# A change to a kernel

A Trainium2 kernel in raw Bass. Each change is traced through the code before it is run; then its result is given, and at the end why.

## The inputs

From the reference program:

~~~python
kernel_name = 'mk_flamingo_gated_d1_seqx_r4_6d3a7f'
~~~

The reference program's inputs, by name, type and shape:

~~~text
x: float32 [16, 128, 256]
ctx_1024: float32 [16, 128, 256]
g_xattn: float32 [1]
g_ffn: float32 [1]
L0_xattn_Wq: float32 [256, 256]
L0_xattn_Wk: float32 [256, 256]
L0_xattn_Wv: float32 [256, 256]
L0_xattn_Wo: float32 [256, 256]
L0_ffn_w1: float32 [1024, 256]
L0_ffn_conv_w: float32 [1024, 1, 3]
L0_ffn_conv_b: float32 [1024]
L0_ffn_w2: float32 [256, 1024]
~~~

## The kernel

This version passes the check below.

~~~python
from contextlib import ExitStack
import concourse.bass as bass
from concourse import mybir
F32 = mybir.dt.float32
F32R = mybir.dt.float32r
BF16 = mybir.dt.bfloat16
ALU = mybir.AluOpType
ACT = mybir.ActivationFunctionType
AX = mybir.AxisListType
P = 128
NB = 16
D = 256
KD = D // P
NH = 16
DH = D // NH
HID = 1024
NC_ = HID // P
NG = 4
GH = NH // NG
ROW = P // NG
VW = DH + 1
AVW = P
SB = 4
GT = SB * P
NGRP = NB // SB
F_LAG = SB + 2
F_STEP = NC_ // SB
EPS_LN = 1e-5
EPS_Q = 1e-5
QMAX = 127.0
WARM = 14
PIECES = 4
ROUND = 12582912.0
def wait(eng, sem, value):
    if isinstance(value, int) and value <= 0:
        return
    eng.wait_ge(sem, value)
def apart(eng, passed):
    eng.sem_inc(passed, 1)
def build(nc, x, ctxT, wqT, wkT, wvT, woT, w1T, w2T, cwb, gates, out):
    with ExitStack() as stack:
        def sb(name, shape, dt=F32):
            return stack.enter_context(nc.sbuf_tensor(name, shape, dt))
        def ps(name, cols):
            return stack.enter_context(nc.psum_tensor(name, [P, cols], F32))
        def sem(name):
            return stack.enter_context(nc.semaphore(name))
        ident = sb("ident", [P, P])
        ident16 = sb("ident16", [P, P], BF16)
        ones = sb("ones", [P, P])
        head_mask = sb("head_mask", [P, 2])
        shift_row = sb("shift_row", [P, 2])
        minus_half = sb("minus_half", [P, 1])
        minus_round = sb("minus_round", [P, 1])
        plus_round = sb("plus_round", [P, 1])
        wq = sb("wq", [P, KD * D])
        wk = sb("wk", [P, KD * D])
        wv = sb("wv", [P, KD * D])
        wo = sb("wo", [P, KD * D])
        w1f = sb("w1f", [P, KD * HID])
        w2f = sb("w2f", [P, NC_ * D])
        w1q = sb("w1q", [P, KD * HID], BF16)
        w2q = sb("w2q", [P, NC_ * D], BF16)
        conv = sb("conv", [P, 4 * NC_])
        gate_row = sb("gate_row", [1, 2])
        gate = sb("gate", [P, 2])
        abs_sum = sb("abs_sum", [P, 2])
        w_mean = sb("w_mean", [P, 2])
        w_scale = sb("w_scale", [P, 2])
        w_deq = sb("w_deq", [P, 2])
        xin = [sb(f"xin{i}", [P, D]) for i in range(2)]
        cin = [sb(f"cin{i}", [P, KD * P]) for i in range(2)]
        xres = sb("xres", [P, NB * D])
        stats1 = sb("stats1", [P, 6])
        mv1 = sb("mv1", [P, 2])
        var1 = sb("var1", [P, 1])
        rstd1 = sb("rstd1", [P, 1])
        xn = [sb(f"xn{i}", [P, D]) for i in range(2)]
        xnT = sb("xnT", [P, KD * P])
        QT = [sb(f"QT{i}", [P, KD * P]) for i in range(2)]
        KT = [sb(f"KT{i}", [P, KD * 2 * P]) for i in range(2)]
        Qs = sb("Qs", [P, KD * 2 * P])
        QTr = sb("QTr", [P, KD * P], F32R)
        KTr = sb("KTr", [P, KD * 2 * P], F32R)
        V = [sb(f"V{i}", [P, (NH - 1) * VW + AVW]) for i in range(2)]
        smax = sb("smax", [P, NH])
        negmax = sb("negmax", [P, KD * 2 * P])
        prob = [sb(f"prob{g}", [P, GH * P]) for g in range(NG)]
        rden = sb("rden", [P, NH])
        att = sb("att", [P, D])
        attT = sb("attT", [P, KD * P])
        stats2 = sb("stats2", [P, 6])
        mv2 = sb("mv2", [P, 2])
        var2 = sb("var2", [P, 1])
        rstd2 = sb("rstd2", [P, 1])
        xn2 = sb("xn2", [P, D])
        qa = sb("qa", [P, 4])
        xq = sb("xq", [P, D], BF16)
        deq_diag = sb("deq_diag", [P, P])
        xqT = sb("xqT", [P, KD * NB * P], BF16)
        deq = sb("deq", [P, NB * P])
        hid = [sb(f"hid{i}", [P, GT]) for i in range(2)]
        y = sb("y", [P, NGRP * NC_ * GT])
        z = [sb(f"z{i}", [P, HID]) for i in range(2)]
        zmax = [sb(f"zmax{i}", [P, 4]) for i in range(2)]
        zdeq = [sb(f"zdeq{i}", [P, 1]) for i in range(SB)]
        zq = [sb(f"zq{i}", [P, HID]) for i in range(2)]
        zqT = [sb(f"zqT{i}", [P, HID], BF16) for i in range(2)]
        ps_max2 = ps("ps_max2", 1024)
        ps_max = [ps_max2[:, 0:512], ps_max2[:, 512:1024]]
        ps_score = ps("ps_score", 1024)
        ps_proj = ps("ps_proj", 1024)
        ps_av = ps("ps_av", 512)
        ps_h = ps("ps_h", 512)
        ps_k, ps_v = ps_proj[:, 0:256], ps_proj[:, 256:512]
        ps_xT, ps_q = ps_proj[:, 512:768], ps_proj[:, 768:1024]
        ps_maxT = ps_score[:, 0:KD * 2 * P]
        shared = [ps_proj[:, 512:1024], ps_h[:, :]]
        ps_aT, ps_o = [b[:, 0:256] for b in shared], [b[:, 256:512] for b in shared]
        ps_xqT, ps_deq = [b[:, 0:128].bitcast(BF16) for b in shared], [b[:, 256:384] for b in shared]
        ps_setup = ps_proj[:, 0:4]
        ps_z, ps_zq = [ps_score, ps_max2], ps_proj
        ps_f = ps_av[:, 0:D]
        ident_zero, ident_done, ident16_done, const_done = (
            sem("ident_zero"), sem("ident_done"), sem("ident16_done"), sem("const_done"))
        shift_row_done, negmax_zero, v_ones = sem("shift_row_done"), sem("negmax_zero"), sem("v_ones")
        x_in = [sem(f"x_in{i}") for i in range(2)]
        c_in = [sem(f"c_in{i}") for i in range(2)]
        wk_in, wv_in, wq_in, wo_in = sem("wk_in"), sem("wv_in"), sem("wq_in"), sem("wo_in")
        small_in, gate_in, xres_in, w1_in, w2_in = (
            sem("small_in"), sem("gate_in"), sem("xres_in"), sem("w1_in"), sem("w2_in"))
        abs_done, sums_ready, gate_ready, gate_done = (
            sem("abs_done"), sem("sums_ready"), sem("gate_ready"), sem("gate_done"))
        mean_done, scale_done, deq_done, wq1_step, wq2_step = (
            sem("mean_done"), sem("scale_done"), sem("deq_done"), sem("wq1_step"), sem("wq2_step"))
        st1_done, mv1_done, var1_done, rstd1_done, xn_done = (
            sem("st1_done"), sem("mv1_done"), sem("var1_done"), sem("rstd1_done"), sem("xn_done"))
        xT_ready, xT_done, kv_ready, k_done, v_done, q_ready, q_done = (
            sem("xT_ready"), sem("xT_done"), sem("kv_ready"), sem("k_done"), sem("v_done"), sem("q_ready"), sem("q_done"))
        kr_done, qr_done, max_ready, max_done, neg_done, mT_ready, shift_done = (
            sem("kr_done"), sem("qr_done"), sem("max_ready"), sem("max_done"),
            sem("neg_done"), sem("mT_ready"), sem("shift_done"))
        score_ready, exp_done, av_ready, rden_done, att_done, aT_ready, aT_done, o_ready = (
            sem("score_ready"), sem("exp_done"), sem("av_ready"), sem("rden_done"), sem("att_done"),
            sem("aT_ready"), sem("aT_done"), sem("o_ready"))
        x1_done, st2_done, mv2_done, var2_done, rstd2_done, xn2_done, qa_step, round_done = (
            sem("x1_done"), sem("st2_done"), sem("mv2_done"), sem("var2_done"), sem("rstd2_done"),
            sem("xn2_done"), sem("qa_step"), sem("round_done"))
        diag_done, xq_ready, xq_done = sem("diag_done"), sem("xq_ready"), sem("xq_done")
        h_ready, raw_done, hid_done, tap1_done, tap0_done, conv_done, z_done = (
            sem("h_ready"), sem("raw_done"), sem("hid_done"), sem("tap1_done"), sem("tap0_done"), sem("conv_done"), sem("z_done"))
        zT_ready, zmax_step, zs_done, zdeq_done, zq_done, zqT_ready, zqT_done, f_ready, res_done = (
            sem("zT_ready"), sem("zmax_step"), sem("zs_done"), sem("zdeq_done"), sem("zq_done"),
            sem("zqT_ready"), sem("zqT_done"), sem("f_ready"), sem("res_done"))
        w1q_done, w2q_done, zqT_half = sem("w1q_done"), sem("w2q_done"), sem("zqT_half")
        gp_passed, dve_passed, act_passed = sem("gp_passed"), sem("dve_passed"), sem("act_passed")
        stored, const_ones, mask_done = sem("stored"), sem("const_ones"), sem("mask_done")
        block = stack.enter_context(nc.Block())
        def late_tiles(j, k):
            first = (None, (0, 1), (2, 4), (5, 7))[j]
            return () if first is None else range(first[k], (first + ((2, 5, 8)[j - 1],))[k + 1])
        def loads(b, p):
            return 8 * (b - p) + 16
        @block.sync
        def _(sp):
            def load_x(b, p):
                wait(sp, xn_done, b - 1)
                sp.dma_start(xin[p][:, :], x[bass.ds(b * P, P), :]).then_inc(x_in[p], 16)
            def load_c(b, p):
                wait(sp, kv_ready, b - 1)
                sp.dma_start(cin[p][:, :], ctxT[bass.ds(b * P, P), :]).then_inc(c_in[p], 16)
            tiled = "(k p) n -> p k n"
            def load_w(dst, src, k, done):
                sp.dma_start(dst[:, :].rearrange("p (k n) -> p k n", k=k), src.rearrange(tiled, p=P)).then_inc(done, 16)
            load_x(0, 0)
            load_c(0, 0)
            load_w(wk, wkT, KD, wk_in)
            load_w(wv, wvT, KD, wv_in)
            load_w(wq, wqT, KD, wq_in)
            load_x(1, 1)
            load_c(1, 1)
            sp.dma_start(gate_row[:, :], gates).then_inc(gate_in, 16)
            load_w(w1f, w1T, KD, w1_in)
            load_x(2, 0)
            load_w(w2f, w2T, NC_, w2_in)
            load_w(wo, woT, KD, wo_in)
            load_c(2, 0)
            load_x(3, 1)
            sp.dma_start(conv[:, :], cwb).then_inc(small_in, 16)
            sp.dma_start(xres[:, :].rearrange("p (b n) -> p b n", b=NB),
                         x.rearrange("(b p) n -> p b n", p=P)).then_inc(xres_in, 16)
            load_c(3, 1)
            with sp.Fori(4, NB - 1, 2) as i:
                for p in range(2):
                    load_x(i + p, p)
                    load_c(i + p, p)
            with sp.Fori(0, NB) as v:
                sp.wait_ge(res_done, v + 1)
                sp.dma_start(out[bass.ds(v * P, P), :], xres[:, bass.ds(v * D, D)]).then_inc(stored, 16)
            sp.wait_ge(stored, 16 * NB)
        @block.gpsimd
        def _(gp):
            gp.memset(ident[:, :], 0.0).then_inc(ident_zero, 1)
            gp.memset(minus_half[:, :], -0.5).then_inc(const_done, 1)
            gp.memset(minus_round[:, :], -ROUND).then_inc(const_done, 1)
            gp.memset(plus_round[:, :], ROUND).then_inc(const_done, 1)
            gp.wait_ge(ident_zero, 1)
            gp.affine_select(out=ident[:, :], in_=ident[:, :], compare_op=ALU.not_equal, fill=1.0, base=0,
                             pattern=[[-1, P]], channel_multiplier=1).then_inc(ident_done, 1)
            gp.wait_ge(const_done, 1)
            def inv_std(b, mv, var, rstd, mv_done, var_done, rstd_done):
                gp.wait_ge(mv_done, b + 1)
                apart(gp, gp_passed)
                gp.tensor_scalar(var[:, :], mv[:, 1:2], EPS_LN, None, ALU.add).then_inc(var_done, 1)
                gp.wait_ge(var_done, b + 1)
                gp.tensor_tensor(rstd[:, :], var[:, :], minus_half[:, :], ALU.pow).then_inc(rstd_done, 1)
            def inv_std1(b):
                inv_std(b, mv1, var1, rstd1, mv1_done, var1_done, rstd1_done)
            def inv_std2(b):
                inv_std(b, mv2, var2, rstd2, mv2_done, var2_done, rstd2_done)
            def dequantise(G, c):
                gp.wait_ge(raw_done, NC_ * G + c + 2)
                gp.wait_ge(conv_done, NC_ * G + c + 1)
                apart(gp, gp_passed)
                gp.tensor_tensor(hid[c % 2][:, :], y[:, bass.ds((G * NC_ + c) * GT, GT)], deq[:, bass.ds(G * GT, GT)],
                                 ALU.mult).then_inc(hid_done, 1)
            def step(b, ln=True, c=True, tiles=()):
                if ln:
                    inv_std1(b + 2)
                for tile in tiles[:F_STEP]:
                    dequantise(*tile)
                if c:
                    inv_std2(b - 1)
                for tile in tiles[F_STEP:]:
                    dequantise(*tile)
            inv_std1(0)
            inv_std1(1)
            step(0, c=False)
            for b in range(1, F_LAG):
                step(b)
            with gp.Fori(0, NGRP - 2) as G:
                for q in range(SB):
                    step(SB * G + F_LAG + q, tiles=[(G, F_STEP * q + i) for i in range(F_STEP)])
            for q in range(2):
                step(NB - 2 + q, ln=False, tiles=[(NGRP - 2, 2 * F_STEP * q + i) for i in range(2 * F_STEP)])
            inv_std2(NB - 1)
            for c in range(NC_):
                dequantise(NGRP - 1, c)
        @block.tensor
        def _(pe):
            def x_transpose(b, p):
                pe.wait_ge(xn_done, b + 1)
                wait(pe, q_done, b)
                wait(pe, x1_done, b - 2)
                wait(pe, xq_done, b - 3)
                for t in range(KD):
                    mm = pe.transpose(ps_xT[:, t * P:(t + 1) * P], xn[p][:, t * P:(t + 1) * P], ident[:, :])
                mm.then_inc(xT_ready, 1)
            def project_k(b, p):
                pe.wait_ge(c_in[p], loads(b, p))
                wait(pe, v_done, b)
                for t in range(KD):
                    for k in range(KD):
                        pe.matmul(ps_k[:, t * P:(t + 1) * P], wk[:, k * D + t * P:k * D + (t + 1) * P],
                                  cin[p][:, k * P:(k + 1) * P], start=(k == 0), stop=(k == KD - 1))
            def project_v(b, p):
                for k in range(KD):
                    mm = pe.matmul(ps_v, cin[p][:, k * P:(k + 1) * P], wv[:, k * D:(k + 1) * D],
                                   start=(k == 0), stop=(k == KD - 1))
                mm.then_inc(kv_ready, 1)
            def project_q(b):
                pe.wait_ge(xT_done, b + 1)
                for t in range(KD):
                    for k in range(KD):
                        mm = pe.matmul(ps_q[:, t * P:(t + 1) * P], wq[:, k * D + t * P:k * D + (t + 1) * P],
                                       xnT[:, k * P:(k + 1) * P], start=(k == 0), stop=(k == KD - 1))
                mm.then_inc(q_ready, 1)
            def row_scores(b, g):
                pe.wait_ge(kr_done, b + 1)
                pe.wait_ge(qr_done, b + 1)
                wait(pe, max_done, NG * b + g - 1)
                rows = slice(g * ROW, (g + 1) * ROW)
                for t in range(KD):
                    mm = pe.matmul(ps_max[g % 2][:, t * 2 * P:(t + 1) * 2 * P], QTr[rows, t * P:(t + 1) * P],
                                   KTr[rows, t * 2 * P:(t + 1) * 2 * P], start=True, stop=True)
                mm.then_inc(max_ready, 1)
            def max_transpose(b):
                pe.wait_ge(neg_done, b + 1)
                wait(pe, exp_done, NG * b - 1)
                for j in range(KD * 2):
                    mm = pe.transpose(ps_maxT[:, j * P:(j + 1) * P], negmax[:, j * P:(j + 1) * P], ident[:, :])
                mm.then_inc(mT_ready, 1)
            def scores(b, p, g):
                pe.wait_ge(k_done, b + 1)
                pe.wait_ge(shift_done, b + 1)
                wait(pe, exp_done, NG * b + g - 1)
                rows = slice(g * ROW, (g + 1) * ROW)
                for j in range(GH):
                    mm = pe.matmul(ps_score[:, (g % 2) * 512 + j * P:(g % 2) * 512 + (j + 1) * P],
                                   KT[p][rows, j * P:(j + 1) * P], Qs[rows, j * P:(j + 1) * P], start=True, stop=True)
                mm.then_inc(score_ready, 1)
            def weigh(b, p, g):
                pe.wait_ge(exp_done, NG * b + g + 1)
                if g == 0:
                    pe.wait_ge(v_done, b + 1)
                    wait(pe, att_done, b)
                for j in range(GH):
                    h = GH * g + j
                    mm = pe.matmul(ps_av[:, h * VW:h * VW + AVW], prob[g][:, j * P:(j + 1) * P],
                                   V[p][:, h * VW:h * VW + AVW], start=True, stop=True)
                mm.then_inc(av_ready, 1)
            def att_transpose(b, late=0):
                pe.wait_ge(att_done, b + 1)
                if late:
                    pe.wait_ge(raw_done, 1 + NC_ * (NGRP - 1))
                elif isinstance(b, int) and b + 3 > NB:
                    pe.wait_ge(xq_done, b - 1)
                else:
                    pe.wait_ge(q_done, b + 3)
                for t in range(KD):
                    mm = pe.transpose(ps_aT[late][:, t * P:(t + 1) * P], att[:, t * P:(t + 1) * P], ident[:, :])
                mm.then_inc(aT_ready, 1)
            def project_out(b, late=0):
                pe.wait_ge(aT_done, b + 1)
                for t in range(KD):
                    mm = pe.matmul(ps_o[late], attT[:, t * P:(t + 1) * P], wo[:, t * D:(t + 1) * D],
                                   start=(t == 0), stop=(t == KD - 1))
                mm.then_inc(o_ready, 1)
            def int_transpose(b, late=0):
                pe.wait_ge(diag_done, b + 1)
                pe.wait_ge(x1_done, min(b + 2, NB) if isinstance(b, int) else b + 2)
                if late:
                    wait(pe, xq_done, b)
                for k in range(KD):
                    pe.transpose(ps_xqT[late][:, k * P:(k + 1) * P], xq[:, k * P:(k + 1) * P], ident16[:, :])
                pe.matmul(ps_deq[late], ones[:, :], deq_diag[:, :], start=True, stop=True).then_inc(xq_ready, 1)
            def step(b, p, a=True, proj=True, c=True, d=True, extra=lambda k: None):
                n, np_ = b + 1, 1 - p
                if a and proj:
                    x_transpose(n, np_)
                    project_k(n, np_)
                    project_v(n, np_)
                max_transpose(b)
                extra(0)
                if a and proj:
                    project_q(n)
                scores(b, p, 0)
                if c:
                    att_transpose(b - 1)
                scores(b, p, 1)
                weigh(b, p, 0)
                if a:
                    row_scores(n, 0)
                if c:
                    project_out(b - 1)
                extra(1)
                scores(b, p, 2)
                weigh(b, p, 1)
                if a:
                    row_scores(n, 1)
                extra(2)
                scores(b, p, 3)
                if d:
                    int_transpose(b - 2)
                weigh(b, p, 2)
                if a:
                    row_scores(n, 2)
                extra(3)
                if a:
                    row_scores(n, 3)
                weigh(b, p, 3)
            def hidden(G, c):
                pe.wait_ge(raw_done, 1 + NC_ * G + c)
                pe.wait_ge(xq_done, SB * (G + 1))
                for k in range(KD):
                    mm = pe.matmul(ps_h[:, :], w1q[:, k * HID + c * P:k * HID + (c + 1) * P],
                                   xqT[:, bass.ds(k * NB * P + G * GT, GT)],
                                   start=(k == 0), stop=(k == KD - 1))
                mm.then_inc(h_ready, 1)
            def tiles(G, quarter, n=F_STEP):
                def place(k):
                    for i in range(n):
                        if i == k:
                            hidden(G, n * quarter + i)
                return place
            pe.wait_ge(ident_done, 1)
            for i in range(WARM):
                pe.matmul(ps_av[:, 0:P], ident[:, :], ident[:, :], start=True, stop=True)
            x_transpose(0, 0)
            pe.wait_ge(wk_in, 16)
            project_k(0, 0)
            pe.wait_ge(wv_in, 16)
            project_v(0, 0)
            pe.wait_ge(wq_in, 16)
            project_q(0)
            project_k(1, 1)
            x_transpose(1, 1)
            row_scores(0, 0)
            project_v(1, 1)
            row_scores(0, 1)
            project_q(1)
            row_scores(0, 2)
            row_scores(0, 3)
            pe.wait_ge(gate_in, 16)
            pe.wait_ge(const_ones, 1)
            pe.wait_ge(v_done, 2)
            pe.matmul(ps_setup[:, 0:2], ones[0:1, :], gate_row[:, :], start=True, stop=True)
            pe.wait_ge(abs_done, 1)
            pe.matmul(ps_setup[:, 2:4], ones[:, :], abs_sum[:, :], start=True, stop=True).then_inc(sums_ready, 1)
            pe.wait_ge(ident16_done, 1)
            pe.wait_ge(v_ones, 2)
            step(0, 0, proj=False, c=False, d=False)
            pe.wait_ge(wo_in, 16)
            pe.wait_ge(gate_done, 1)
            pe.wait_ge(mean_done, 1)
            step(1, 1, d=False)
            for b in range(2, F_LAG):
                step(b, b % 2)
            pe.wait_ge(w1q_done, PIECES)
            with pe.Fori(0, NGRP - 2) as G:
                for q in range(SB):
                    step(SB * G + F_LAG + q, q % 2, extra=tiles(G, q))
            for q in range(2):
                step(NB - 2 + q, q, a=(q == 0), extra=tiles(NGRP - 2, q, 2 * F_STEP))
            def z_transpose(G, j):
                pe.wait_ge(z_done, SB * G + j + 1)
                for c in range(NC_):
                    mm = pe.transpose(ps_z[j % 2][:, c * P:(c + 1) * P], z[j % 2][:, c * P:(c + 1) * P], ident[:, :])
                mm.then_inc(zT_ready, 1)
            def zq_transpose(G, j):
                pe.wait_ge(zq_done, SB * G + j + 1)
                for c in range(NC_):
                    mm = pe.transpose(ps_zq[:, c * P:(c + 1) * P], zq[j % 2][:, c * P:(c + 1) * P], ident[:, :])
                mm.then_inc(zqT_ready, 1)
            def project_down(v, j):
                wait(pe, res_done, v)
                pe.wait_ge(zqT_done, v + 1)
                pe.wait_ge(zqT_half, v + 1)
                for c in range(NC_):
                    mm = pe.matmul(ps_f, zqT[j % 2][:, c * P:(c + 1) * P], w2q[:, c * D:(c + 1) * D],
                                   start=(c == 0), stop=(c == NC_ - 1))
                mm.then_inc(f_ready, 1)
            def slots(G, first=False, last=False, extra=lambda j, k: None):
                for j in range(SB):
                    if j + 1 < SB:
                        z_transpose(G, j + 1)
                    elif not last:
                        z_transpose(G + 1, 0)
                    extra(j, 0)
                    if j > 0 or not first:
                        project_down(SB * G + j - 1, (j - 1) % 2)
                    extra(j, 1)
                    zq_transpose(G, j)
            def last_work(j, k):
                if (j, k) == (1, 0):
                    int_transpose(NB - 1, 1)
                for c in late_tiles(j, k):
                    hidden(NGRP - 1, c)
            att_transpose(NB - 1, 1)
            project_out(NB - 1, 1)
            pe.wait_ge(xq_done, NB - 2)
            pe.wait_ge(w2q_done, PIECES)
            z_transpose(0, 0)
            int_transpose(NB - 2, 1)
            slots(0, first=True, extra=last_work)
            with pe.Fori(1, NGRP - 1) as G:
                slots(G)
            slots(NGRP - 1, last=True)
            project_down(NB - 1, 1)
        @block.scalar
        def _(act):
            def x_copy(b):
                act.wait_ge(xT_ready, b + 1)
                act.activation(xnT[:, :], ps_xT, ACT.Copy).then_inc(xT_done, 1)
            def k_copy(b, p):
                act.wait_ge(kv_ready, b + 1)
                wait(act, score_ready, NG * (b - 1))
                for dst, bias, done in ((KT[p], shift_row, k_done), (KTr, None, kr_done)):
                    if dst is KTr:
                        wait(act, max_ready, NG * b)
                    for e in range(2):
                        ac = act.activation(dst[:, :].rearrange("p (t e k) -> p t e k", t=KD, e=2)[:, :, e, :],
                                            ps_k.rearrange("p (t k) -> p t k", t=KD),
                                            ACT.Identity if bias is not None else ACT.Copy,
                                            bias=bias[:, e:e + 1] if bias is not None else 0.0,
                                            scale=head_mask[:, e:e + 1])
                    ac.then_inc(done, 1)
            def v_copy(b, p):
                wait(act, av_ready, NG * (b - 1))
                act.activation(V[p][:, 0:NH * VW].rearrange("p (h w) -> p h w", w=VW)[:, :, 0:DH],
                               ps_v.rearrange("p (h w) -> p h w", w=DH), ACT.Copy).then_inc(v_done, 1)
            def q_copy(b, p):
                act.wait_ge(q_ready, b + 1)
                wait(act, shift_done, b - 1)
                act.activation(QTr[:, :], ps_q, ACT.Copy).then_inc(qr_done, 1)
                act.activation(QT[p][:, :], ps_q, ACT.Copy).then_inc(q_done, 1)
            def exponent(b, g):
                act.wait_ge(score_ready, NG * b + g + 1)
                wait(act, av_ready, NG * (b - 1) + g + 1)
                act.activation(prob[g][:, :], ps_score[:, (g % 2) * 512:(g % 2 + 1) * 512], ACT.Exp,
                               scale=DH ** -0.5).then_inc(exp_done, 1)
            def att_copy(b, late=0):
                act.wait_ge(aT_ready, b + 1)
                wait(act, o_ready, b)
                act.activation(attT[:, :], ps_aT[late], ACT.Copy).then_inc(aT_done, 1)
            def int_copy(b, late=0):
                act.wait_ge(xq_ready, b + 1)
                apart(act, act_passed)
                act.activation(xqT[:, :].rearrange("p (k n) -> p k n", n=NB * P)[:, :, bass.ds(b * P, P)],
                               ps_xqT[late].rearrange("p (k n) -> p k n", n=P), ACT.Copy)
                act.activation(deq[:, bass.ds(b * P, P)], ps_deq[late], ACT.Copy).then_inc(xq_done, 1)
            def step(b, p, a=True, proj=True, c=True, d=True, extra=lambda k: None):
                n, np_ = b + 1, 1 - p
                if a and proj:
                    x_copy(n)
                    k_copy(n, np_)
                    q_copy(n, np_)
                extra(0)
                exponent(b, 0)
                if a and proj:
                    v_copy(n, np_)
                if c:
                    att_copy(b - 1)
                exponent(b, 1)
                extra(1)
                exponent(b, 2)
                extra(2)
                exponent(b, 3)
                if d:
                    int_copy(b - 2)
                extra(3)
                extra(4)
            def raw_copy(G, c):
                act.wait_ge(h_ready, NC_ * G + c + 1)
                apart(act, act_passed)
                act.activation(y[:, bass.ds((G * NC_ + c) * GT, GT)], ps_h[:, :], ACT.Copy).then_inc(raw_done, 1)
            def middle_tap(G, c):
                act.wait_ge(hid_done, NC_ * G + c + 1)
                apart(act, act_passed)
                act.activation(y[:, bass.ds((G * NC_ + c) * GT, GT)], hid[c % 2][:, :], ACT.Identity,
                               bias=conv[:, 4 * c + 3:4 * c + 4],
                               scale=conv[:, 4 * c + 1:4 * c + 2]).then_inc(tap1_done, 1)
            def tiles(G, quarter, n=F_STEP):
                def place(k):
                    if 0 < k <= n and (n == F_STEP or quarter == 0 or k < n):
                        middle_tap(G, n * quarter + k - 1)
                    if k < n:
                        raw_copy(G, n * quarter + k)
                return place
            x_copy(0)
            act.wait_ge(mask_done, 1)
            act.wait_ge(v_ones, 2)
            act.wait_ge(shift_row_done, 1)
            k_copy(0, 0)
            v_copy(0, 0)
            q_copy(0, 0)
            act.wait_ge(w1_in, 16)
            act.activation(y[:, 0:KD * HID], w1f[:, :], ACT.Abs, accum_out=abs_sum[:, 0:1])
            x_copy(1)
            k_copy(1, 1)
            v_copy(1, 1)
            q_copy(1, 1)
            act.wait_ge(w2_in, 16)
            act.activation(y[:, KD * HID:2 * KD * HID], w2f[:, :], ACT.Abs,
                           accum_out=abs_sum[:, 1:2]).then_inc(abs_done, 1)
            act.wait_ge(sums_ready, 1)
            act.activation(gate[:, :], ps_setup[:, 0:2], ACT.Tanh).then_inc(gate_done, 1)
            step(0, 0, proj=False, c=False, d=False)
            step(1, 1, d=False)
            for b in range(2, F_LAG):
                step(b, b % 2)
            act.wait_ge(small_in, 16)
            with act.Fori(0, NGRP - 2) as G:
                for q in range(SB):
                    step(SB * G + F_LAG + q, q % 2, extra=tiles(G, q))
            for q in range(2):
                step(NB - 2 + q, q, a=(q == 0), extra=tiles(NGRP - 2, q, 2 * F_STEP))
            def silu(G, j):
                act.wait_ge(conv_done, NC_ * (G + 1) + 2)
                apart(act, act_passed)
                act.activation(z[j % 2][:, :].rearrange("p (c n) -> p c n", n=P),
                               y[:, bass.ds(G * NC_ * GT, NC_ * GT)].rearrange("p (c s n) -> p s c n", c=NC_, n=P)[:, j],
                               ACT.Silu).then_inc(z_done, 1)
            def quantise(G, j):
                act.wait_ge(zs_done, SB * G + j + 1)
                act.activation(zq[j % 2][:, :], ps_z[j % 2][:, :], ACT.Identity, bias=plus_round[:, :],
                               scale=zmax[j % 2][:, 2:3]).then_inc(zq_done, 1)
            def quantised_copy(G, j):
                act.wait_ge(zqT_ready, SB * G + j + 1)
                act.activation(zqT[j % 2][:, 0:HID // 2], ps_zq[:, 0:HID // 2], ACT.Identity,
                               bias=minus_round[:, :]).then_inc(zqT_done, 1)
            def slots(G, last=False, extra=lambda j, k: None):
                for j in range(SB):
                    extra(j, 0)
                    quantise(G, j)
                    extra(j, 1)
                    if j + 2 < SB:
                        silu(G, j + 2)
                    elif not last:
                        silu(G + 1, j + 2 - SB)
                    quantised_copy(G, j)
            def last_work(j, k):
                if (j, k) == (1, 0):
                    int_copy(NB - 1, 1)
                for c in late_tiles(j, k):
                    raw_copy(NGRP - 1, c)
                    if c > 0:
                        middle_tap(NGRP - 1, c - 1)
                if (j, k) == (SB - 1, 1):
                    middle_tap(NGRP - 1, NC_ - 1)
            att_copy(NB - 1, 1)
            silu(0, 0)
            middle_tap(NGRP - 2, NC_ - 1)
            silu(0, 1)
            int_copy(NB - 2, 1)
            act.wait_ge(const_done, 3)
            slots(0, extra=last_work)
            with act.Fori(1, NGRP - 1) as G:
                slots(G)
            slots(NGRP - 1, last=True)
        @block.vector
        def _(dve):
            def at(b):
                return xres[:, bass.ds(b * D, D)]
            def norm_stats1(b, p):
                dve.wait_ge(x_in[p], loads(b, p))
                dve.bn_stats(stats1[:, :], xin[p][:, :]).then_inc(st1_done, 1)
                dve.wait_ge(st1_done, b + 1)
                apart(dve, dve_passed)
                dve.bn_aggr(mv1[:, :], stats1[:, :]).then_inc(mv1_done, 1)
            def norm1(b, p):
                dve.wait_ge(rstd1_done, b + 1)
                wait(dve, xT_ready, b - 1)
                dve.tensor_scalar(xn[p][:, :], xin[p][:, :], mv1[:, 0:1], rstd1[:, :],
                                  ALU.subtract, ALU.mult).then_inc(xn_done, 1)
            def row_max(b, g):
                dve.wait_ge(max_ready, NG * b + g + 1)
                dve.tensor_reduce(smax[:, g * GH:(g + 1) * GH],
                                  ps_max[g % 2].rearrange("p (j k) -> p j k", j=GH),
                                  AX.X, ALU.max).then_inc(max_done, 1)
            def negate_max(b):
                cols = negmax[:, :].rearrange("p (t e g f d) -> p t e g f d", t=KD, e=2, g=NG, f=2)
                sm = smax[:, :].rearrange("p (g t e) -> p t e g", g=NG, t=KD)
                dve.wait_ge(max_done, NG * (b + 1))
                wait(dve, mT_ready, b)
                for e in range(2):
                    ins = dve.tensor_scalar(cols[:, :, e, :, 1 - e, 0], sm[:, :, e, :], -1.0, None, ALU.mult)
                ins.then_inc(neg_done, 1)
            def shift_q(b, p):
                dve.wait_ge(mT_ready, b + 1)
                dve.wait_ge(q_done, b + 1)
                for e in range(2):
                    qs, mT = (a.rearrange("p (t e q) -> p t e q", t=KD, e=2)[:, :, e, :] for a in (Qs[:, :], ps_maxT))
                    ins = dve.scalar_tensor_tensor(qs, QT[p][:, :].rearrange("p (t q) -> p t q", t=KD),
                                                   head_mask[:, e:e + 1], mT, ALU.mult, ALU.add)
                ins.then_inc(shift_done, 1)
            def normalise(b):
                av = ps_av[:, 0:NH * VW].rearrange("p (h w) -> p h w", w=VW)
                dve.wait_ge(av_ready, NG * (b + 1))
                dve.reciprocal(rden[:, :].unsqueeze(2), av[:, :, DH:VW]).then_inc(rden_done, 1)
                dve.wait_ge(rden_done, b + 1)
                wait(dve, aT_ready, b)
                dve.tensor_tensor(att[:, :].rearrange("p (h w) -> p h w", w=DH), av[:, :, 0:DH],
                                  rden[:, :].unsqueeze(2).broadcast_to([P, NH, DH]), ALU.mult).then_inc(att_done, 1)
            def residual1(b, late=0):
                dve.wait_ge(o_ready, b + 1)
                dve.scalar_tensor_tensor(at(b), ps_o[late], gate[:, 0:1], at(b), ALU.mult, ALU.add).then_inc(x1_done, 1)
                dve.wait_ge(x1_done, b + 1)
                apart(dve, dve_passed)
                dve.bn_stats(stats2[:, :], at(b)).then_inc(st2_done, 1)
                dve.wait_ge(st2_done, b + 1)
                apart(dve, dve_passed)
                dve.bn_aggr(mv2[:, :], stats2[:, :]).then_inc(mv2_done, 1)
            def quantise1(b):
                dve.wait_ge(rstd2_done, b + 1)
                dve.tensor_scalar(xn2[:, :], at(b), mv2[:, 0:1], rstd2[:, :],
                                  ALU.subtract, ALU.mult).then_inc(xn2_done, 1)
                dve.wait_ge(xn2_done, b + 1)
                dve.tensor_reduce(qa[:, 0:1], xn2[:, :], AX.X, ALU.max,
                                  apply_absolute_value=True).then_inc(qa_step, 1)
                dve.wait_ge(qa_step, 3 * b + 1)
                dve.tensor_scalar(qa[:, 1:2], qa[:, 0:1], EPS_Q, 1.0 / QMAX, ALU.max, ALU.mult).then_inc(qa_step, 1)
                dve.wait_ge(qa_step, 3 * b + 2)
                dve.tensor_scalar(qa[:, 3:4], qa[:, 1:2], w_mean[:, 0:1], None, ALU.mult)
                dve.reciprocal(qa[:, 2:3], qa[:, 1:2]).then_inc(qa_step, 1)
                dve.wait_ge(qa_step, 3 * b + 3)
                dve.tensor_scalar(xn2[:, :], xn2[:, :], qa[:, 2:3], ROUND, ALU.mult, ALU.add).then_inc(round_done, 1)
                wait(dve, xq_ready, b)
                dve.tensor_scalar(deq_diag[:, :], ident[:, :], qa[:, 3:4], None, ALU.mult)
                dve.wait_ge(round_done, b + 1)
                dve.tensor_scalar(xq[:, :], xn2[:, :], ROUND, None, ALU.subtract).then_inc(diag_done, 1)
            def step(b, p, a=True, ln=True, c=True, d=True, extra=lambda k: None):
                n = b + 1
                if ln:
                    norm_stats1(b + 2, p)
                shift_q(b, p)
                if d:
                    quantise1(b - 2)
                if ln:
                    norm1(b + 2, p)
                extra(0)
                if a:
                    row_max(n, 0)
                if c:
                    residual1(b - 1)
                extra(1)
                if a:
                    row_max(n, 1)
                extra(2)
                extra(3)
                if a:
                    row_max(n, 2)
                    row_max(n, 3)
                    negate_max(n)
                normalise(b)
                extra(4)
            def outer_taps(G, cs):
                h3 = [hid[c % 2][:, :].rearrange("p (s n) -> p s n", n=P) for c in cs]
                y3 = [y[:, bass.ds((G * NC_ + c) * GT, GT)].rearrange("p (s n) -> p s n", n=P) for c in cs]
                for h, o, c in zip(h3, y3, cs):
                    dve.wait_ge(tap1_done, NC_ * G + c + 1)
                    dve.scalar_tensor_tensor(o[:, :, 1:P], h[:, :, 0:P - 1], conv[:, 4 * c:4 * c + 1], o[:, :, 1:P],
                                             ALU.mult, ALU.add).then_inc(tap0_done, 1)
                for h, o, c in zip(h3, y3, cs):
                    dve.wait_ge(tap0_done, NC_ * G + c + 1)
                    dve.scalar_tensor_tensor(o[:, :, 0:P - 1], h[:, :, 1:P], conv[:, 4 * c + 2:4 * c + 3],
                                             o[:, :, 0:P - 1], ALU.mult, ALU.add).then_inc(conv_done, 1)
            def tiles(G, quarter, n=F_STEP):
                first, half = n * quarter, n // 2
                taps = {k: [] for k in range(SB + 1)}
                for i in range(half):
                    taps[i + 2].append(first + i)
                    if quarter > 0:
                        taps[i].append(first - half + i)
                if n == F_STEP and quarter == SB - 1:
                    taps[3].append(first + 1)
                def place(k):
                    if taps[k]:
                        outer_taps(G, taps[k])
                return place
            def ternary(k, wf, wt, i, step_done, done):
                if k == PIECES:
                    return
                n = KD * HID // PIECES
                wf, wt = wf[:, k * n:(k + 1) * n], wt[:, k * n:(k + 1) * n]
                dve.wait_ge(scale_done, 1)
                dve.tensor_scalar(wf, wf, w_scale[:, i:i + 1], 1.0, ALU.mult, ALU.min).then_inc(step_done, 1)
                dve.wait_ge(step_done, 2 * k + 1)
                dve.tensor_scalar(wf, wf, -1.0, ROUND, ALU.max, ALU.add).then_inc(step_done, 1)
                dve.wait_ge(step_done, 2 * k + 2)
                dve.tensor_scalar(wt, wf, ROUND, None, ALU.subtract).then_inc(done, 1)
            norm_stats1(0, 0)
            norm1(0, 0)
            norm_stats1(1, 1)
            norm1(1, 1)
            dve.memset(ones[:, :], 1.0).then_inc(const_ones, 1)
            dve.memset(negmax[:, :], 0.0).then_inc(negmax_zero, 1)
            for i in range(2):
                dve.memset(V[i][:, NH * VW:], 0.0)
                dve.memset(V[i][:, 0:NH * VW].rearrange("p (h w) -> p h w", w=VW)[:, :, DH:VW], 1.0).then_inc(v_ones, 1)
            for i in range(2):
                dve.memset(hid[i][:, 0:1], 0.0).then_inc(conv_done, 1)
            dve.memset(hid[0][:, 1:2], 0.0).then_inc(raw_done, 1)
            dve.wait_ge(ident_done, 1)
            dve.tensor_copy(ident16[:, :], ident[:, :]).then_inc(ident16_done, 1)
            dve.tensor_reduce(head_mask[:, :], ident[:, :].rearrange("p (g e d) -> p e g d", e=2, d=DH),
                              AX.XY, ALU.add).then_inc(mask_done, 1)
            for e in range(2):
                ins = dve.tensor_reduce(shift_row[:, e:e + 1],
                                        ident[:, :].rearrange("p (g f d) -> p g f d", g=NG, f=2)[:, :, 1 - e, 0],
                                        AX.X, ALU.add)
            ins.then_inc(shift_row_done, 1)
            for g in range(NG):
                row_max(0, g)
            dve.wait_ge(negmax_zero, 1)
            negate_max(0)
            step(0, 0, c=False, d=False)
            dve.wait_ge(sums_ready, 1)
            dve.tensor_scalar(w_mean[:, :], ps_setup[:, 2:4], 1.0 / (HID * D), EPS_Q,
                              ALU.mult, ALU.max).then_inc(mean_done, 1)
            dve.wait_ge(mean_done, 1)
            dve.wait_ge(gate_done, 1)
            dve.reciprocal(w_scale[:, :], w_mean[:, :]).then_inc(scale_done, 1)
            dve.tensor_scalar(w_deq[:, 0:1], w_mean[:, 1:2], gate[:, 1:2], None, ALU.mult).then_inc(deq_done, 1)
            dve.wait_ge(xres_in, 16)
            step(1, 1, d=False)
            step(2, 0, extra=lambda k: ternary(k, w1f, w1q, 0, wq1_step, w1q_done))
            step(3, 1, extra=lambda k: ternary(k, w2f, w2q, 1, wq2_step, w2q_done))
            step(4, 0)
            step(5, 1)
            dve.wait_ge(small_in, 16)
            with dve.Fori(0, NGRP - 2) as G:
                for q in range(SB):
                    step(SB * G + F_LAG + q, q % 2, extra=tiles(G, q))
            for q in range(2):
                step(NB - 2 + q, q, a=(q == 0), ln=False, extra=tiles(NGRP - 2, q, 2 * F_STEP))
            def token_scale(G, j):
                v = SB * G + j
                m = zmax[j % 2]
                dve.wait_ge(zT_ready, v + 1)
                dve.tensor_reduce(m[:, 0:1], ps_z[j % 2][:, :], AX.X, ALU.max,
                                  apply_absolute_value=True).then_inc(zmax_step, 1)
                dve.wait_ge(zmax_step, 2 * v + 1)
                dve.tensor_scalar(m[:, 1:2], m[:, 0:1], EPS_Q, 1.0 / QMAX, ALU.max, ALU.mult).then_inc(zmax_step, 1)
                dve.wait_ge(zmax_step, 2 * v + 2)
                dve.reciprocal(m[:, 2:3], m[:, 1:2]).then_inc(zs_done, 1)
                dve.tensor_scalar(zdeq[j][:, :], m[:, 1:2], w_deq[:, 0:1], None, ALU.mult).then_inc(zdeq_done, 1)
            def residual2(v, j):
                dve.wait_ge(f_ready, v + 1)
                dve.wait_ge(zdeq_done, v + 1)
                dve.scalar_tensor_tensor(at(v), ps_f, zdeq[j][:, :], at(v),
                                         ALU.mult, ALU.add).then_inc(res_done, 1)
            def quantised_copy(G, j):
                dve.wait_ge(zqT_ready, SB * G + j + 1)
                dve.tensor_scalar(zqT[j % 2][:, HID // 2:HID], ps_zq[:, HID // 2:HID], ROUND, None,
                                  ALU.subtract).then_inc(zqT_half, 1)
            def slots(G, first=False, last=False, extra=lambda j, k: None):
                for j in range(SB):
                    if j + 1 < SB:
                        token_scale(G, j + 1)
                    elif not last:
                        token_scale(G + 1, 0)
                    extra(j, 0)
                    if j > 0 or not first:
                        residual2(SB * G + j - 1, (j - 1) % SB)
                    extra(j, 1)
                    quantised_copy(G, j)
            def last_work(j, k):
                if (j, k) == (0, 0):
                    outer_taps(NGRP - 2, [NC_ - 1])
                for c in late_tiles(j, k):
                    if c > 0:
                        outer_taps(NGRP - 1, [c - 1])
                if (j, k) == (SB - 1, 1):
                    outer_taps(NGRP - 1, [NC_ - 1])
            quantise1(NB - 2)
            outer_taps(NGRP - 2, [NC_ - 2])
            residual1(NB - 1, 1)
            dve.wait_ge(deq_done, 1)
            token_scale(0, 0)
            quantise1(NB - 1)
            slots(0, first=True, extra=last_work)
            with dve.Fori(1, NGRP - 1) as G:
                slots(G)
            slots(NGRP - 1, last=True)
            residual2(NB - 1, SB - 1)
def kernel(x, ctx_1024, g_xattn, g_ffn, L0_xattn_Wq, L0_xattn_Wk, L0_xattn_Wv, L0_xattn_Wo,
           L0_ffn_w1, L0_ffn_conv_w, L0_ffn_conv_b, L0_ffn_w2):
    import numpy as np
    import concourse.bacc as bacc
    from concourse.bass_utils import run_bass_kernel_spmd
    ctx = np.asarray(ctx_1024).reshape(NB, P, KD, P).transpose(0, 3, 2, 1)
    taps = np.asarray(L0_ffn_conv_w).reshape(NC_, P, 3).transpose(1, 0, 2)
    bias = np.asarray(L0_ffn_conv_b).reshape(NC_, P, 1).transpose(1, 0, 2)
    def heads(w):
        return np.asarray(w).reshape(KD, NG, 2, DH, D).transpose(1, 0, 2, 3, 4).reshape(D, D)
    arrays = {
        "x": np.asarray(x).reshape(NB * P, D),
        "ctxT": ctx.reshape(NB * P, KD * P),
        "wqT": np.asarray(L0_xattn_Wq).T,
        "wkT": np.asarray(L0_xattn_Wk).T,
        "wvT": heads(L0_xattn_Wv).T,
        "woT": heads(np.asarray(L0_xattn_Wo).T),
        "w1T": np.asarray(L0_ffn_w1).T,
        "w2T": np.asarray(L0_ffn_w2).T,
        "cwb": np.concatenate([taps, bias], axis=2).reshape(P, 4 * NC_),
        "gates": np.concatenate([np.asarray(g_xattn), np.asarray(g_ffn)]).reshape(1, 2),
    }
    arrays = {k: np.ascontiguousarray(v) for k, v in arrays.items()}
    nc = bacc.Bacc("TRN2", target_bir_lowering=False, num_devices=1)
    aps = [nc.dram_tensor(k, v.shape, F32, kind="ExternalInput").ap() for k, v in arrays.items()]
    out = nc.dram_tensor("out", (NB * P, D), F32, kind="ExternalOutput").ap()
    build(nc, *aps, out)
    r = run_bass_kernel_spmd(nc, [arrays], core_ids=[0])
    return r.results[0]["out"].reshape(NB, P, D)
~~~

## The check

Each version is built for the chip and then run in the instruction-level simulator with its race detector on. The run must end, and the outputs must be finite and agree with the reference within bounds. A version can fail by a data race, a semaphore race, a deadlock, NaN or inf, wrong values, a read of memory that it has not written, or a refusal by the build. The simulator fills memory that was never written with NaN and refuses most reads of bytes that still belong to an earlier tile.

## Change 1, to the kernel above

~~~diff
--- before.py
+++ after.py
@@ -118,7 +118,7 @@
         shared = [ps_proj[:, 512:1024], ps_h[:, :]]
         ps_aT, ps_o = [b[:, 0:256] for b in shared], [b[:, 256:512] for b in shared]
         ps_xqT, ps_deq = [b[:, 0:128].bitcast(BF16) for b in shared], [b[:, 256:384] for b in shared]
-        ps_setup = ps_proj[:, 0:4]
+        ps_setup = ps_h[:, 0:4]
         ps_z, ps_zq = [ps_score, ps_max2], ps_proj
         ps_f = ps_av[:, 0:D]
         ident_zero, ident_done, ident16_done, const_done = (
@@ -340,7 +340,8 @@
                     x_transpose(n, np_)
                     project_k(n, np_)
                     project_v(n, np_)
-                max_transpose(b)
+                if not a or proj:
+                    max_transpose(b)
                 extra(0)
                 if a and proj:
                     project_q(n)
@@ -393,30 +394,30 @@
             project_v(0, 0)
             pe.wait_ge(wq_in, 16)
             project_q(0)
+            row_scores(0, 0)
+            row_scores(0, 1)
+            x_transpose(1, 1)
+            row_scores(0, 2)
             project_k(1, 1)
-            x_transpose(1, 1)
-            row_scores(0, 0)
+            row_scores(0, 3)
             project_v(1, 1)
-            row_scores(0, 1)
+            max_transpose(0)
             project_q(1)
-            row_scores(0, 2)
-            row_scores(0, 3)
+            pe.wait_ge(ident16_done, 1)
+            pe.wait_ge(v_ones, 2)
+            step(0, 0, proj=False, c=False, d=False)
             pe.wait_ge(gate_in, 16)
             pe.wait_ge(const_ones, 1)
-            pe.wait_ge(v_done, 2)
             pe.matmul(ps_setup[:, 0:2], ones[0:1, :], gate_row[:, :], start=True, stop=True)
             pe.wait_ge(abs_done, 1)
             pe.matmul(ps_setup[:, 2:4], ones[:, :], abs_sum[:, :], start=True, stop=True).then_inc(sums_ready, 1)
-            pe.wait_ge(ident16_done, 1)
-            pe.wait_ge(v_ones, 2)
-            step(0, 0, proj=False, c=False, d=False)
             pe.wait_ge(wo_in, 16)
-            pe.wait_ge(gate_done, 1)
-            pe.wait_ge(mean_done, 1)
             step(1, 1, d=False)
             for b in range(2, F_LAG):
                 step(b, b % 2)
             pe.wait_ge(w1q_done, PIECES)
+            pe.wait_ge(gate_done, 1)
+            pe.wait_ge(mean_done, 1)
             with pe.Fori(0, NGRP - 2) as G:
                 for q in range(SB):
                     step(SB * G + F_LAG + q, q % 2, extra=tiles(G, q))
@@ -449,10 +450,10 @@
                     extra(j, 0)
                     if j > 0 or not first:
                         project_down(SB * G + j - 1, (j - 1) % 2)
+                    zq_transpose(G, j)
                     extra(j, 1)
-                    zq_transpose(G, j)
             def last_work(j, k):
-                if (j, k) == (1, 0):
+                if (j, k) == (0, 1):
                     int_transpose(NB - 1, 1)
                 for c in late_tiles(j, k):
                     hidden(NGRP - 1, c)
@@ -472,10 +473,10 @@
             def x_copy(b):
                 act.wait_ge(xT_ready, b + 1)
                 act.activation(xnT[:, :], ps_xT, ACT.Copy).then_inc(xT_done, 1)
-            def k_copy(b, p):
+            def k_copy(b, p, rounded=True):
                 act.wait_ge(kv_ready, b + 1)
                 wait(act, score_ready, NG * (b - 1))
-                for dst, bias, done in ((KT[p], shift_row, k_done), (KTr, None, kr_done)):
+                for dst, bias, done in ((KT[p], shift_row, k_done), (KTr, None, kr_done))[:2 if rounded else 1]:
                     if dst is KTr:
                         wait(act, max_ready, NG * b)
                     for e in range(2):
@@ -551,21 +552,24 @@
             act.wait_ge(mask_done, 1)
             act.wait_ge(v_ones, 2)
             act.wait_ge(shift_row_done, 1)
-            k_copy(0, 0)
+            k_copy(0, 0, rounded=False)
+            q_copy(0, 0)
             v_copy(0, 0)
-            q_copy(0, 0)
-            act.wait_ge(w1_in, 16)
-            act.activation(y[:, 0:KD * HID], w1f[:, :], ACT.Abs, accum_out=abs_sum[:, 0:1])
             x_copy(1)
             k_copy(1, 1)
             v_copy(1, 1)
             q_copy(1, 1)
-            act.wait_ge(w2_in, 16)
-            act.activation(y[:, KD * HID:2 * KD * HID], w2f[:, :], ACT.Abs,
-                           accum_out=abs_sum[:, 1:2]).then_inc(abs_done, 1)
+            def weight_sums(k):
+                if k == 1:
+                    act.wait_ge(w1_in, 16)
+                    act.activation(y[:, 0:KD * HID], w1f[:, :], ACT.Abs, accum_out=abs_sum[:, 0:1])
+                if k == 2:
+                    act.wait_ge(w2_in, 16)
+                    act.activation(y[:, KD * HID:2 * KD * HID], w2f[:, :], ACT.Abs,
+                                   accum_out=abs_sum[:, 1:2]).then_inc(abs_done, 1)
+            step(0, 0, proj=False, c=False, d=False, extra=weight_sums)
             act.wait_ge(sums_ready, 1)
             act.activation(gate[:, :], ps_setup[:, 0:2], ACT.Tanh).then_inc(gate_done, 1)
-            step(0, 0, proj=False, c=False, d=False)
             step(1, 1, d=False)
             for b in range(2, F_LAG):
                 step(b, b % 2)
@@ -591,16 +595,16 @@
                                bias=minus_round[:, :]).then_inc(zqT_done, 1)
             def slots(G, last=False, extra=lambda j, k: None):
                 for j in range(SB):
+                    quantise(G, j)
                     extra(j, 0)
-                    quantise(G, j)
-                    extra(j, 1)
                     if j + 2 < SB:
                         silu(G, j + 2)
                     elif not last:
                         silu(G + 1, j + 2 - SB)
                     quantised_copy(G, j)
+                    extra(j, 1)
             def last_work(j, k):
-                if (j, k) == (1, 0):
+                if (j, k) == (0, 1):
                     int_copy(NB - 1, 1)
                 for c in late_tiles(j, k):
                     raw_copy(NGRP - 1, c)
@@ -770,6 +774,12 @@
                                         ident[:, :].rearrange("p (g f d) -> p g f d", g=NG, f=2)[:, :, 1 - e, 0],
                                         AX.X, ALU.add)
             ins.then_inc(shift_row_done, 1)
+            dve.wait_ge(k_done, 1)
+            dve.wait_ge(mask_done, 1)
+            for e in range(2):
+                kr, k = (a[:, :].rearrange("p (t e k) -> p t e k", t=KD, e=2)[:, :, e, :] for a in (KTr, KT[0]))
+                ins = dve.tensor_scalar(kr, k, head_mask[:, e:e + 1], None, ALU.mult)
+            ins.then_inc(kr_done, 1)
             for g in range(NG):
                 row_max(0, g)
             dve.wait_ge(negmax_zero, 1)
@@ -823,8 +833,8 @@
                     extra(j, 0)
                     if j > 0 or not first:
                         residual2(SB * G + j - 1, (j - 1) % SB)
+                    quantised_copy(G, j)
                     extra(j, 1)
-                    quantised_copy(G, j)
             def last_work(j, k):
                 if (j, k) == (0, 0):
                     outer_taps(NGRP - 2, [NC_ - 1])
~~~

### Trace

1. Hunks in order.
- `ps_setup` moves from `ps_proj[:, 0:4]` to `ps_h[:, 0:4]`.
- PE `step` skips `max_transpose(b)` when `a` holds and `proj` does not.
- The PE prologue is reordered. `max_transpose(0)` becomes explicit, the setup matmuls follow `step(0)`, `v_done >= 2` goes, and the `gate_done`/`mean_done` waits move to just before the group loop.
- PE `slots` puts `zq_transpose` before `extra(j, 1)`, and `int_transpose(15)` goes to (0, 1).
- ACT `k_copy` gains `rounded`. The prologue puts `q_copy(0)` before `v_copy(0)`, and the weight sums move into `step(0)`.
- ACT `slots` runs `quantise` first and `extra(j, 1)` last, with `int_copy(15)` at (0, 1).
- DVE writes block 0's `KTr` from `KT[0]` and increments `kr_done`.
- DVE `slots` puts `quantised_copy` before `extra(j, 1)`.

2. Is the new `KTr` value right? `KT[0]` holds `ps_k*head_mask + shift_row`. Column e of `shift_row` is nonzero only on rows with f = 1-e, where column e of `head_mask` is 0. Multiplying by `head_mask` again removes the shift and keeps k. The output tile is F32R, both inputs are SBUF tiles starting at partition 0, and one of them is a [P,1] scalar. The values and the operands both fit.

3. Who writes `KT[0]` first? DVE has `dve.wait_ge(k_done, 1)`, and ACT's `k_copy(0, 0, rounded=False)` increments it after e = 1. ACT itself needs `mask_done`, `v_ones` and `shift_row_done`, all issued by DVE before this wait, so no cycle forms. `KT[0]` is next written by `k_copy(2, 0)` after `score_ready >= 4`, which needs `shift_done` from a later DVE instruction.

4. `kr_done` now has two producers. Could ACT's increment meet PE's wait for 1? ACT's first `KTr` write is `k_copy(1, 1)`, behind `max_ready >= 4`. PE raises that only in `row_scores(0, 3)`, after `kr_done >= 1`. The increments are chained DVE, PE, ACT, and so are the `KTr` writes.

5. PE prologue by hand.
- `row_scores(0,0)` needs `kr_done` 1 and `qr_done` 1.
- `x_transpose(1,1)` needs `xn_done` 2 and `q_done` 1, which protects the `ps_xT/ps_q` bank.
- `row_scores(0,2)` needs `max_done` 1.
- `project_k(1,1)` needs `v_done` 1, from the ACT copy after `q_copy(0)`.
- `row_scores(0,3)` needs `max_done` 2.
- `max_transpose(0)` needs `neg_done` 1, reached after four DVE maxima.
- `project_q(1)` needs `xT_done` 2.

ACT's `q_copy(1,1)` overwrites `QTr` after `q_ready` 2, now behind all four row scores. Every wait is supplied by earlier work.

6. Is any max transpose doubled or lost? In `step(0, proj=False)` the condition is false, and the explicit call replaces it. `step(15, a=False)` gives `not a`, and the other steps have proj true. `mT_ready` rises once per block.

7. Weight sums in `step(0)`: k = 1 falls before exponent 2 and k = 2 before exponent 3. SP reaches `w2_in` after `load_x(2, 0)`, which needs only `xn_done` 1. PE finishes `step(0)` without needing `sums_ready`, then waits for `abs_done`. DVE `ternary` on `w1f`/`w2f` waits for `scale_done`, which follows `mean_done`, `sums_ready` and `abs_done`. No hang appears.

8. `ps_h` as the setup bank: nothing else uses it before `hidden(0, 0)`, and PE waits for both `gate_done` and `mean_done` before that loop. The second `start=True` clears bits, not data, so columns 0:2 stay. The dropped `v_done >= 2` protected the old bank; `project_k(2, 0)` still has its own `v_done` 2 and `weigh(1)` its own.

9. Are the two reads of `ps_setup` ordered? ACT reads columns 0:2 (`Tanh`) and DVE reads columns 2:4 (`w_mean`), both after `sums_ready`. Previously ACT's tanh preceded exponent(0, 0), and DVE's read followed `normalise(0)`, which needs `av_ready` 4 and hence those exponents. That chain is gone, since tanh now follows the whole ACT `step(0)` and DVE's `wait_ge(gate_done, 1)` stands after the `w_mean` read. The Trainium skill's PSUM page counts a ScalarE read against a VectorE read in one bank and quadrant as a collision if simultaneous. The bytes are disjoint and both are reads, so the values carry no data dependence. In time, DVE must first run the reciprocal and multiply of `normalise(0)` after `av_ready` 4, while ACT is free after its last exponent and PE's two small matmuls follow `weigh(0,3)` directly. An overlap is therefore unlikely but not excluded by a semaphore. This stays open as a risk.

10. `slots(0)` first trips.
- PE: `z_transpose(1)`, `zq_transpose(0)` [zq_done 1], `int_transpose(15)` [diag_done 16, x1_done 16, xq_done 15], `z_transpose(2)` [z_done 3], `hidden(3,0)` [raw_done 25, xq_done 16], `project_down(0)`, `zq_transpose(1)` [zq_done 2], `hidden(3,1)` [raw_done 26].
- ACT: `quantise(0)`, `silu(2)`, copy(0), `int_copy(15)`, `quantise(1)`, `raw_copy(3,0)`, `silu(3)`, copy(1), `raw_copy(3,1)`, `middle_tap(3,0)`.
- DVE: scale(1), tap (2,7), copy(0), scale(2), `residual2(0)`, copy(1), taps (3,0).

`xq_done` 15 comes from `int_copy(14)` before the slots and `diag_done` 16 from `quantise1(15)`, so the earlier position has its producers.

11. Later trips. At j = 2, PE runs hidden 2 and 3 before `project_down(1)`. ACT's tap 2 needs `hid_done` 27, so GPSIMD needs `conv_done` 27 = 2 + 24 + 1, given by DVE's taps (3,0) in the previous slot. At j = 3, tap 5 needs `conv_done` 30, meaning taps through (3,3), issued at DVE (2,1). Tap 7 needs 32, through (3,5), issued at (3,0). `hidden(3,7)` needs `raw_done` 32 from `raw_copy(3,6)`. No cycle forms.

12. Buffer reuse in the slots. `zq_transpose(j)` still follows `project_down(j-1)`, whose `zqT_done` and `zqT_half` waits cover both readers of `ps_proj`. `z_transpose(j+1)` follows `zq_transpose(j-1)`, whose `zq_done` covers `quantise(j-1)` and, through `zs_done`, the reduce. `silu(j+2)` still follows `quantise(j)`, which is behind `zT_ready`. `ps_f` keeps `res_done`, and `residual2` precedes the next need for it. Loop trips G = 1 and 2 and the last group have empty extras and keep this order.

13. Weighing. No deadlock, stale value or unwritten read was found. The riskiest new write, `KTr` by DVE, is closed by `k_done` 1 and by ACT's `max_ready >= 4`. The one remaining weakness is the unordered pair of reads in the `ps_h` bank, which matters only if it is treated as a bank conflict despite disjoint, read-only columns. The forecast leans to a pass, with a data race as the alternative.

Verdict before the run: it passes the check (chance of passing: 69 in 100).

### Result

The version failed with a data race.

~~~text
PsumBankConflict: PSUM bank conflict (core 0): DVE READ(ps_h) and the earlier Activation READ(ps_h) both use PSUM bank 7, partitions 0-31, and nothing orders them: the earlier instruction is Activation instruction #21 and engine DVE is only synchronized with Activation instructions through #20.
Prior Instruction I-2390 : ACT Activation wait:S[sums_ready]>=1 out=[dt.float32@gate_set:[[2, 128], [1, 2]]] in=[dt.float32@ps_h_set:[[512, 128], [1, 2]], 0, 1, 0] func=ActivationFunctionType.Tanh  update:S[gate_done]++1
Current Instruction I-3301 : DVE TensorScalarPtr wait:S[sums_ready]>=1 out=[dt.float32@w_mean_set:[[2, 128], [1, 2]]] in=[dt.float32@ps_h_set+2:[[512, 128], [1, 2]], 0.000003814697265625, 0.00001] op0=AluOpType.mult reverse0=False op1=AluOpType.max reverse1=False apply_transpose=False is_tensor_scalar_addr=False is_scalar_tensor_tensor=False is_tensor_tensor_scan=False negate_second_output=False  update:S[mean_done]++1
~~~

## Trying a fix

Step 9 already isolates the fault: ACT's Tanh, Activation instruction #21, and DVE's `w_mean` instruction both read `ps_h` in PSUM bank 7, partitions 0-31. Both wait for `sums_ready`; DVE's sync reaches only #20. The repair must place `gate_done` before DVE's read.

~~~diff
--- before.py
+++ after.py
@@ -787,8 +787,8 @@
             step(0, 0, c=False, d=False)
             dve.wait_ge(sums_ready, 1)
+            dve.wait_ge(gate_done, 1)
             dve.tensor_scalar(w_mean[:, :], ps_setup[:, 2:4], 1.0 / (HID * D), EPS_Q,
                               ALU.mult, ALU.max).then_inc(mean_done, 1)
             dve.wait_ge(mean_done, 1)
-            dve.wait_ge(gate_done, 1)
             dve.reciprocal(w_scale[:, :], w_mean[:, :]).then_inc(scale_done, 1)
             dve.tensor_scalar(w_deq[:, 0:1], w_mean[:, 1:2], gate[:, 1:2], None, ALU.mult).then_inc(deq_done, 1)
~~~

Tanh increments `gate_done` on completion, so DVE's read of `ps_setup[:, 2:4]` now follows ACT's read. Tanh needs only `sums_ready` and earlier ACT work, none of which waits for `w_mean`, so no cycle forms. The moved wait still precedes the read of `gate` for `w_deq`. No semaphore count changes. The remaining risk is a fault in the reordered prologue or slots that this stop hid; their waits trace through, so a pass is likely. Chance of passing: 88 in 100.

The patched version passed the check.

The pass confirms that `gate_done`, waited for before the `w_mean` read, orders the two reads; the patched version was not run on a chip. This cures the fault and keeps the whole change, but gives up any overlap of the pair. The cause's "must place `gate_done` before DVE's read" is too strong: a wait in ACT before the Tanh for the `mean_done` increment would order them too. No hunk was tested alone.

## Why change 1 failed

The Trainium skill's PSUM page gives the rule that the check applies: two engines in one bank and quadrant at once collide, disjoint columns and read against read included. Before the change, ACT's order from the tanh through the exponents of block 0, and DVE's wait for `av_ready` 4 in `normalise(0)`, kept the reads apart.

On a chip the harm depends on the two short reads overlapping; that was not run.

The trace in hindsight. Step 9 found the exact pair and the lost chain, then went wrong in its weighing: "An overlap is therefore unlikely but not excluded by a semaphore." The check asks whether anything orders the two accesses, not how likely an overlap is. Step 13 repeated the error with "disjoint, read-only columns", although the page cited in step 9 counts both as a collision. With the old chain gone and no wait for `mean_done` ahead of the Tanh, the position of DVE's `gate_done` wait, after its read, left nothing to order the two.

Step 9's account of the instruction order is right: PE's two matmuls follow `weigh(0, 3)` in its queue, ACT raises `abs_done` before exponent(0, 3), and DVE still has the reciprocal and multiply of `normalise(0)` after `av_ready` 4. None of it is a wait between the two reads.

Step 8 treated the move to `ps_h` as the bank question. The pair would share a bank in `ps_proj` too; the moved tanh is what removed the order, and the patched version restores one without moving the tanh or the bank back.

To carry over. When an instruction that reads PSUM moves past work whose semaphore chain another engine relied on, look for a completion wait, or a chain of them, between it and every access by another engine to that bank and quadrant, read against read and disjoint columns included, and do not weigh how likely the overlap is.
